# A change to a kernel

A Trainium2 kernel in raw Bass. Each change is traced through the code before it is run; then its result is given, and at the end why.

## The inputs

From the reference program:

~~~python
kernel_name = 'mk_gnn_resnorm_d2_gnn_r8_fd6dff'
_drawn_inputs = setup_inputs
def setup_inputs(seed: int=0):
    np.random.seed(seed)
    _w = jnp.asarray
    def _rec_inputs():
        import jax
        import jax.numpy as jnp
        _gk = jax.random.key(seed)
        x = -0.0009044 + 1 * jax.random.normal(jax.random.fold_in(_gk, 1), (12500, 16), jnp.float32)
        src = jax.random.randint(jax.random.fold_in(_gk, 2), (400000,), 0, 12500, jnp.int32)
        dst = jax.random.randint(jax.random.fold_in(_gk, 3), (400000,), 0, 12500, jnp.int32)
        _o = jnp.argsort(dst, stable=True)
        src = src[_o]
        dst = dst[_o]
        edge_attr_16 = 0.000189758 + 1.00013 * jax.random.normal(jax.random.fold_in(_gk, 11), (400000, 16), jnp.float32)
        edge_attr_2 = jax.random.uniform(jax.random.fold_in(_gk, 12), (400000, 2), jnp.float32, 0.0, 1)
        return (x, src, dst, edge_attr_16, edge_attr_2)
    x, src, dst, edge_attr_16, edge_attr_2 = _rec_inputs()
    def _L0_gnn_setup():
        import jax, jax.numpy as jnp
        import numpy as np
        N_NODES = 12500
        N_EDGES = 400000
        N_CH = 16
        DT_MIN, DT_MAX = (0.01, 2.0)
        EPS = 1e-06
        key = jax.random.key(seed)
        k1, k2, k3 = jax.random.split(key, 3)
        u = jax.random.normal(k1, (N_NODES, N_CH), dtype=jnp.float32)
        edge_index = jax.random.randint(k2, (2, N_EDGES), 0, N_NODES, dtype=jnp.int64)
        edge_attr = jax.random.uniform(k3, (N_EDGES, 2), dtype=jnp.float32)
        dt = jnp.full((1,), 0.2, dtype=jnp.float32)
        g = jnp.full((1,), 9.81, dtype=jnp.float32)
        return {'u': u, 'edge_index': edge_index, 'edge_attr': edge_attr, 'dt': dt, 'g': g}
    _L0_gnn_all = _L0_gnn_setup()
    _L0_gnn_in = {k: v for k, v in _L0_gnn_all.items() if k in ('dt', 'g')}
    del _L0_gnn_all
    def _L1_gnn_setup():
        import jax, jax.numpy as jnp
        import numpy as np
        N_NODES = 12500
        N_EDGES = 400000
        D_FEAT = 16
        key = jax.random.key(seed)
        k1, k2, k3 = jax.random.split(key, 3)
        x = jax.random.normal(k1, (N_NODES, D_FEAT), dtype=jnp.float32)
        edge_index = jax.random.randint(k2, (2, N_EDGES), 0, N_NODES, dtype=jnp.int64)
        edge_attr = jax.random.normal(k3, (N_EDGES, D_FEAT), dtype=jnp.float32)
        return {'x': x, 'edge_index': edge_index, 'edge_attr': edge_attr}
    _L1_gnn_all = _L1_gnn_setup()
    _L1_gnn_in = {k: v for k, v in _L1_gnn_all.items() if k in ()}
    del _L1_gnn_all
    return {'x': x, 'src': src, 'dst': dst, 'edge_attr_16': edge_attr_16, 'edge_attr_2': edge_attr_2, 'L0_gnn_dt': _L0_gnn_in['dt'], 'L0_gnn_g': _L0_gnn_in['g']}
def setup_inputs(seed=0):
    import zlib
    import numpy as np
    out = dict(_drawn_inputs(seed))
    spreads = {}
    factors = {}
    for name, (base, spread) in spreads.items():
        noise = np.random.default_rng([zlib.crc32(name.encode()), seed]).standard_normal(out[name].shape)
        drawn = base * np.exp(spread * noise) if base else spread * noise
        out[name] = jnp.asarray(drawn.astype(out[name].dtype))
    for name, factor in factors.items():
        out[name] = (out[name] * factor).astype(out[name].dtype)
    return out
~~~

## The kernel

This version passes the check below. Parts that the changes do not touch are left out, as marked.

~~~python
import concourse.bass as bass
from concourse import mybir
from contextlib import ExitStack
def gnn_kernel(nc, x, src, dst, edge_attr_16, edge_attr_2, dt_in, g_in, out):
    f32, bf16, f16, i32 = mybir.dt.float32, mybir.dt.bfloat16, mybir.dt.float16, mybir.dt.int32
    ALU = mybir.AluOpType
    ACT = mybir.ActivationFunctionType
    AX = mybir.AxisListType.X
    ds = bass.ds
    P = 128
    NODES, F = x.shape
    EDGES = src.shape[0]
    J = 25
    CH = P * J
    C = EDGES // CH
    assert C * CH == EDGES and C % 2 == 1 and C <= P and C >= 7
    LO = P // F
    HI = -(-NODES // LO)
    HB = -(-HI // 32) * 8
    HCOL = 4 * HB
    WIN = 112
    SPL = 3
    HLV = 2
    V = 2 * F + 2
    ONE = V - 1
    PADN = NODES + 140
    XR = 125
    XC = NODES // XR
    HT = -(-HI // P)
    FULLH = NODES // LO // P
    SIXTEENS = XR // 16 * 16
    RING, LEAD = 13, 12
    assert XR == C
    assert NODES <= 1 << 14 and WIN == 16 * 7
    EPS = 1e-5
    xparts_d = nc.dram_tensor("xparts_d", [PADN, SPL * F], bf16, kind="Internal").ap()
    rel_d = nc.dram_tensor("rel_d", [C, CH], f16, kind="Internal").ap()
# ... lines 38 to 42 left out
    with ctx:
        def sb(name, shape, dt):
            return ctx.enter_context(nc.sbuf_tensor(name, shape, dt))
        def pb(name, shape, dt):
            return ctx.enter_context(nc.psum_tensor(name, shape, dt))
        def sem(name):
            return ctx.enter_context(nc.semaphore(name))
        src_i = sb("src_i", [P, 2, J], i32)
        dst_i = sb("dst_i", [P, 2, J], i32)
        a2 = sb("a2", [P, 2, J * 2], f32)
        a16 = sb("a16", [P, 2, J * F], f32)
        x_src = sb("x_src", [P, 2, J * F], f32)
        xwin = sb("xwin", [P, SPL * F], bf16)
# ... lines 56 to 65 left out
        lo_i = sb("lo_i", [P, J], i32)
        hi_i = sb("hi_i", [P, J], i32)
        hi_f = sb("hi_f", [P, 2, J], f32)
        lo_hot = sb("lo_hot", [P, J, LO], f16)
        SPREAD = J * HLV * LO * F
        spread_lo = sb("spread_lo", [P, SPREAD + J * LO * F], f16)
        lo_rows = spread_lo[:, SPREAD:].rearrange("p (j l f) -> p j l f", l=LO, f=F)
        dx = sb("dx", [P, J], f32)
        w = sb("w", [P, J], f32)
        x_dst = sb("x_dst", [P, J, F], f32)
        x_dst_more = sb("x_dst_more", [P, J, F], f32)
        left = sb("left", [P, J, ONE], f32)
        pay = sb("pay", [P, J, F + 1], f32)
        parts = sb("parts", [P, J, SPL, V], bf16)
        halves = sb("halves", [P, J, HLV, F], f16)
        spread = spread_lo[:, 0:SPREAD].rearrange("p (j k l f) -> p j k l f", j=J, k=HLV, l=LO)
        fin_mem = sb("fin_mem", [P, HT * LO * V + 5 * HT * LO], f32)
        top = sb("top", [P, J], f32)
        scale = sb("scale", [P, 2, J], f32)
        unscale = sb("unscale", [P, J], f32)
        scaled = sb("scaled", [P, J, F], f32)
        hi_hot = sb("hi_hot", [P, RING, HCOL], bf16)
        dst_sum = sb("dst_sum", [P, PADN], f32)
        col_h = sb("col_h", [P, HCOL], f16)
        col_i = sb("col_i", [P, P], i32)
        col_f = sb("col_f", [P, P], f32)
        row_i = sb("row_i", [P, 1], i32)
        row_f = sb("row_f", [P, 1], f32)
        row_neg = sb("row_neg", [P, 1], f32)
        ident = sb("ident", [P, P], f32)
        ident_b = sb("ident_b", [P, P], bf16)
        x_fin = sb("x_fin", [P, HT, P], f32)
        before = sb("before", [P, P], f32)
# ... lines 99 to 104 left out
        base_all = sb("base_all", [P, P], f32)
        base_tab = sb("base_tab", [1, P], i32)
        more_tab = sb("more_tab", [1, P], i32)
        stage_tab = sb("stage_tab", [1, (C + 1) * 4], i32)
        gdt = sb("gdt", [P, 4], f32)
        ps_src = pb("ps_src", [P, 4, 512], f32)
        ps_x = pb("ps_x", [P, 3, 512], f32)
        ps_w = pb("ps_w", [P, 512], f32)
        PER = 10
        TPB = 512 * 4 // (P * 2)
        turned = ps_x[:, :, :].rearrange("p q n -> p (q n)").bitcast(bf16).rearrange("p (j e) -> p j e", e=P)
        turned_last = ps_w[:, 0:P // 2].bitcast(bf16)
        further_node = fin_mem[:, :].bitcast(bf16)[:, 0:J * P].rearrange("p (j e) -> p j e", e=P)
        x_rows = dst_sum[0:XR, 0:XC * F]
        x_rest = dst_sum[0:XR, XC * F:2 * XC * F].rearrange("p (n f) -> p n f", f=F)
        CLEAR = (2 * XC * F, 2 * XC * F + CH)
        dst_all = dst_sum[0:C, CLEAR[0]:CLEAR[1]].bitcast(i32)
        x_split = spread[:, :, :, :, :].rearrange("p j k l f -> p (j k l f)").bitcast(bf16)[0:XR, 0:XC * SPL * F] \
            .rearrange("p (n k f) -> p n k f", k=SPL, f=F)
# ... lines 124 to 137 left out
        dve_step = sem("dve_step")
# ... lines 139 to 149 left out
        dst_rel_ready = sem("dst_rel_ready")
# ... lines 151 to 156 left out
        slope_ready = sem("slope_ready")
        attr0_ready = sem("attr0_ready")
        attr_left_ready = sem("attr_left_ready")
        attr1_ready = sem("attr1_ready")
        pay_ready = sem("pay_ready")
        lo_ready = sem("lo_ready")
        lo_rows_ready = sem("lo_rows_ready")
        part0_ready = sem("part0_ready")
        left_ready = sem("left_ready")
        part1_ready = sem("part1_ready")
        parts_ready = sem("parts_ready")
        scaled_ready = sem("scaled_ready")
# ... lines 169 to 171 left out
        win_added = sem("win_added")
# ... lines 173 to 200 left out
        PAIRS = (C - 3) // 2
        def bc(ap, axis, n):
            u = ap.unsqueeze(axis)
            shape = list(u.shape)
            shape[axis] = n
            return u.to_broadcast(shape)
        def later(base, g, first):
            return nc.s_assert_within(base + (g - first + 1) * WIN, 0, NODES - 1,
                                      skip_runtime_bounds_check_because="windows are counted up to the one that holds the greatest dst")
        def further_span(eng, c):
            return nc.values_load_multi_w_load_instructions(more_tab[0:1, ds(c, 2)], engines=[eng.engine], min_val=0, max_val=C * (NODES // WIN))[1]
        def further_in(eng, span, body):
            first, last = span
            with eng.If(last > first):
                with eng.Fori(first, last) as g:
                    body(g, first)
        HALF = LO // 2
        turned_src = ps_src[:, :, :].rearrange("p q (h m) -> p (q h) m", m=P)
        def fin_bank(h, half):
            return [ps_x[:, 0, :], ps_x[:, 1, :], ps_x[:, 2, :], ps_w][h % 2 * 2 + half]
        big = fin_mem
        NF = HT * P
# ... lines 223 to 229 left out
        stat = big[:, HT * LO * V:HT * LO * V + 5 * HT * LO]
        H2 = HT // 2
        def stats(q, i=None):
            lo, hi = {None: (0, HT), 0: (0, H2), 1: (H2, HT)}[i]
            return stat[:, q * HT * LO + lo * LO:q * HT * LO + hi * LO]
        assert H2 <= 8 and HT - H2 <= 8
        TURN_AT, PART_AT = 3, 7
        TAIL = NODES * F - FULLH * P * P
        TROW, TCOL = TAIL // P, TAIL % P
        SUM_AT, ROWS_AT = 11, 0
        FIVES = J // 5
        EARLY = 3
        LATE_AT = {2: 1, 3: 1, 8: 2}
        PIECES = {2: ["x_of_dst"], 3: ["x_in", "rel2"], 4: ["dst_hot"], 5: ["diff"], 6: ["attr_left", "dst_hot"], 7: ["pay", "lo"],
                  8: ["dst_hot"], 9: ["scale", "dst_hot"], 10: ["scaled", "attr_parts"], 11: ["left", "dst_hot"], 12: ["parts"], 14: ["dst_rel"],
                  15: ["spread"], 16: ["spread"], 18: ["spread"], 19: ["spread"], 22: ["spread"], 23: ["spread"], 24: ["slope"]}
        FIRST_PIECES = {0: ["dst_rel", "slope"]}
        SECOND_PIECES = {0: ["attr_left", "rel2"] + ["dst_hot"] * 5 + ["attr_parts", "dst_rel", "x_of_dst", "x_in", "lo", "diff", "pay", "scale", "scaled", "left", "parts",
                            "slope"] + ["spread"] * 6}
        FIRST_HALF = ["dst_rel", "slope"]
        A_STEPS, B_STEPS, W_STEPS = 2, 19, 1
        NSTEP = A_STEPS + B_STEPS + W_STEPS
        HOTS_FREE, HOTS_READY = 5, 2
        def slot(j):
            return j % RING
        @block.sync
        def _(sp):
            def load_src(c, b):
                sp.dma_start(src_i[:, b, :], src_v[ds(c, 1), :, :].rearrange("o p j -> (o p) j")).then_inc(src_loaded[b], 16)
            def load_dst(c, b):
                sp.dma_start(dst_i[:, b, :], dst_v[ds(c, 1), :, :].rearrange("o p j -> (o p) j")).then_inc(dst_loaded[b], 16)
            def load_a2(c, b):
                sp.dma_start(a2[:, b, :], a2_v[ds(c, 1), :, :].rearrange("o p j -> (o p) j")).then_inc(a2_loaded[b], 16)
            def load_a16(c, b):
                sp.dma_start(a16[:, b, :], a16_v[ds(c, 1), :, :].rearrange("o p j -> (o p) j")).then_inc(a16_loaded[b], 16)
            def load_rel(c):
                sp.dma_start(rel_all[:, :, :].rearrange("p j e -> p (j e)"), rel_d[ds(c, 1), :].to_broadcast([P, CH])).then_inc(rel_loaded, 16)
            def load_window(c):
                base = sp.value_load(base_tab[0:1, ds(c, 1)], min_val=0, max_val=NODES - 1)
                sp.dma_start(xwin[0:WIN, :], xparts_d[ds(base, WIN), :]).then_inc(win_loaded, 16)
# ... lines 270 to 288 left out
            def reload_src(n, b):
                sp.wait_ge(pay_ready if isinstance(n, int) and n == 0 else lo_ready, n + 1)
                load_src(n + 2, b)
            def reload_edges(m, b):
                sp.wait_ge(dst_rel_ready, m + 1)
                load_dst(m + 2, b)
                sp.wait_ge(x_dst_ready, m + 1)
                load_window(m + 1)
                sp.wait_ge(node_diff_ready, m + 2)
                sp.sem_inc(rel_begun, 1)
                load_rel(m + 2)
                sp.wait_ge(slope_ready, m + 1)
                load_a2(m + 2, b)
                sp.wait_ge(attr_left_ready, m + 1)
                load_a16(m + 2, b)
# ... lines 304 to 336 left out
        def _(pool):
# ... lines 338 to 354 left out
            AHEAD, GROUP = 10, 5
# ... lines 356 to 362 left out
            nc.gpsimd.tensor_tensor(attr.rearrange("p h (l f) -> p (h l) f", f=F),
                                    sum_f.rearrange("p h l v -> p (h l) v")[:, :, F + 1:2 * F + 1],
                                    bc(stat[:, 2 * HT * LO:3 * HT * LO], 2, F), ALU.mult).then_inc(attr_ready, 1)
        @block.scalar
        def _(act):
# ... lines 368 to 372 left out
            act.wait_ge(x_loaded, 32)
            nc.scalar.copy(x_split[:, :, 0, :], x_rows.rearrange("p (n f) -> p n f", f=F)).then_inc(xpart0_ready, 1)
            act.wait_ge(xrest_ready, 1)
            nc.scalar.copy(x_split[:, :, 1, :], x_rest).then_inc(xpart1_ready, 1)
            act.wait_ge(zeros_ready, 1)
            act.dma_start(xparts_d[NODES:NODES + P, :], zeros[:, 0:SPL * F]).then_inc(xparts_stored, 16)
# ... lines 379 to 381 left out
            act.dma_start(xparts_rows[SIXTEENS:XR, :], split_rows[SIXTEENS:XR, :]).then_inc(xparts_stored, 16)
            nc.scalar.copy(dst_sum[:, 0:CLEAR[0]], zeros[:, 0:1].to_broadcast([P, CLEAR[0]])).then_inc(sums_clear, 1)
            nc.scalar.copy(dst_sum[:, CLEAR[1]:PADN], zeros[:, 0:1].to_broadcast([P, PADN - CLEAR[1]])).then_inc(sums_clear, 1)
            act.wait_ge(dst_max_ready, 1)
            nc.scalar.copy(dst_sum[:, CLEAR[0]:CLEAR[1]], zeros[:, 0:1].to_broadcast([P, CH])).then_inc(sums_clear, 1)
            def take_turned():
                for q in range(3):
                    nc.scalar.copy(further_node[0:WIN, q * TPB:(q + 1) * TPB, :], turned[0:WIN, q * TPB:(q + 1) * TPB, :])
                return nc.scalar.copy(further_node[0:WIN, J - 1, :], turned_last[0:WIN, :])
            def further_rows(n):
                base = act.value_load(base_tab[0:1, ds(n, 1)], min_val=0, max_val=NODES - 1)
                span = further_span(act, n)
                def more(g, first):
                    act.wait_ge(more_x, g + 1)
                    act.dma_start(xwin_more[0:WIN, :], xparts_d[ds(later(base, g, first), WIN), :]).then_inc(more_loaded, 16)
                    act.wait_ge(more_turned, g + 1)
                    take_turned().then_inc(more_evac, 1)
                further_in(act, span, more)
            def finish(n, k, b, first=False):
                further_rows(n)
                if not first:
                    attr_parts(n, k, b)
                if isinstance(n, int) and n == 0:
                    act.wait_ge(lo_ready, 1)
                    nc.scalar.copy(lo_rows[:, :, :, :], bc(lo_hot[:, :, :], 3, F)).then_inc(lo_rows_ready, 1)
                act.wait_ge(pay_ready, n + 1)
                nc.scalar.copy(parts[:, :, 0, 0:F + 1], pay[:, :, :]).then_inc(part0_ready, 1)
                act.wait_ge(scaled_ready, n + 1)
                if not (isinstance(n, int) and n == 0):
                    act.wait_ge(spread_ready, n * FIVES)
                nc.scalar.copy(halves[:, :, 0, :], scaled[:, :, :]).then_inc(half0_ready, 1)
                act.wait_ge(left_ready, n + 1)
                nc.scalar.copy(parts[:, :, 1, 0:F + 1], left[:, :, 0:F + 1]).then_inc(part1_ready, 1)
                if not (isinstance(n, int) and n == 0):
                    act.wait_ge(lo_ready, n + 1)
                    nc.scalar.copy(lo_rows[:, :, :, :], bc(lo_hot[:, :, :], 3, F)).then_inc(lo_rows_ready, 1)
            def attr_parts(m, k, b, first=False):
                act.wait_ge(a16_loaded[b], k * 16 + 16)
                if not first:
                    act.wait_ge(window_done, m)
                nc.scalar.copy(parts[:, :, 0, F + 1:2 * F + 1], a16[:, b, :].rearrange("p (j f) -> p j f", f=F)).then_inc(attr0_ready, 1)
                act.wait_ge(attr_left_ready, m + 1)
                nc.scalar.copy(parts[:, :, 1, F + 1:2 * F + 1], left[:, :, F + 1:2 * F + 1]).then_inc(attr1_ready, 1)
            def node_hot(m, b):
                act.wait_ge(rel_loaded, m * 16 + 16)
                if not (isinstance(m, int) and m == 0):
                    act.wait_ge(x_dst_ready, m)
                nc.scalar.activation(node_of_dst[:, :, :], rel_all[:, :, :], ACT.Abs, bias=row_neg[:, 0:1], scale=1.0).then_inc(node_diff_ready, 1)
                act.wait_ge(node_diff_ready, m + 1)
                nc.scalar.activation(node_of_dst[:, :, :], node_of_dst[:, :, :], ACT.Relu, bias=ones[:, 0:1], scale=-1.0).then_inc(node_hot_ready, 1)
            act.wait_ge(row_neg_ready, 1)
            node_hot(0, 0)
# ... lines 434 to 452 left out
            for q in (0, 2):
                nc.scalar.copy(src_t[:, q * HB:(q + 1) * HB], ps_src[:, q, 0:HB]).then_inc(src_in[0], 1)
            def half(t, i):
                return t[:, 0:H2, :] if i == 0 else t[:, H2:HT, :]
# ... lines 457 to 464 left out
        def _(pe):
            pe.wait_ge(tab_sum, 1)
            nc.tensor.matmul(ps_w[0:1, 0:C], lim[0:C, 0:1], ident[0:C, 0:C], start=True, stop=True)
            nc.tensor.matmul(ps_w[0:1, P:P + C + 1], more_f[0:C, :], before[0:C, 0:C + 1], start=True, stop=True)
            nc.tensor.matmul(ps_w[:, 2 * P:2 * P + C], ones[0:C, :], base_diag[0:C, 0:C], start=True, stop=True).then_inc(tab_sum, 1)
            pe.wait_ge(gi_done, 3)
            for q in range(4):
                nc.tensor.matmul(ps_src[:, q, 0:HB], zeros[:, :], col_h[:, q * HB:(q + 1) * HB], start=True, stop=False)
            def turn(hots):
                for j in range(J):
                    last = nc.tensor.transpose(turned[0:WIN, j, :] if j < 3 * TPB else turned_last[0:WIN, :], hots[:, j, :], ident_b[:, :])
                return last
            def take_row(nodes, window, j):
                return nc.tensor.matmul(ps_x[:, j // PER, (j % PER) * SPL * F:(j % PER + 1) * SPL * F],
                                        nodes[0:WIN, j, :], window, start=True, stop=True)
            def take_rows(nodes, window):
                for j in range(J):
                    last = take_row(nodes, window, j)
                return last
            def take_sum(hots, j):
                return nc.tensor.matmul(ps_w[0:SPL * V, 0:WIN], parts[:, j, :, :].rearrange("p k v -> p (k v)"),
                                        hots[:, j, :], start=(j == 0), stop=(j == J - 1))
            def sums(hots):
                for j in range(J):
                    last = take_sum(hots, j)
                return last
            def x_of_dst(m):
                pe.wait_ge(win_loaded, m * 16 + 16)
                pe.wait_ge(node_hot_ready, m + 1)
                take_rows(node_of_dst, xwin[0:WIN, :]).then_inc(x_dst_ready, 1)
            def further_rows(n):
                span = further_span(pe, n)
                def more(g, first):
                    pe.wait_ge(more_hot, g + 1)
                    turn(more_node).then_inc(more_turned, 1)
                    pe.wait_ge(more_loaded, g * 16 + 16)
                    pe.wait_ge(more_evac, g + 1)
                    take_rows(further_node, xwin_more[0:WIN, :]).then_inc(more_x, 1)
                further_in(pe, span, more)
                return span
            def window_sums(n, span, first=False):
                pe.wait_ge(dst_hot_ready, n + 1)
                pe.wait_ge(parts_ready, n + 1)
                if not first:
                    pe.wait_ge(win_added, n)
                sums(dst_of_node).then_inc(win_sum_ready, 1)
                further_sums(span)
            def further_sums(span):
                def more(g, first):
                    pe.wait_ge(more_dhot, g + 1)
                    sums(more_node).then_inc(more_sum, 1)
                further_in(pe, span, more)
            def first_matmul(out_bank, weights, moving, stop):
                return nc.tensor.matmul(out_bank, weights, moving, start=False, stop=stop)
            def matmul_again(out_bank, weights, moving, stop):
                return nc.tensor.add_instruction(mybir.InstMatmult(
                    name=nc.get_next_instruction_name(), engine=pe.engine, start_tensor_calc=False, stop_tensor_calc=stop,
                    tile_size=(P, P), tile_position=(0, 0), ldweights=False,
                    ins=[pe.lower_ap(moving), pe.lower_ap(weights)], outs=[pe.lower_ap(out_bank)]))
            def tile(c, j, stop, does_sums, does_rows):
                if j % HOTS_READY == 0:
                    pe.wait_ge(hi_hot_ready, c * J + j + min(HOTS_READY, J - j))
                for k in range(HLV):
                    weights = spread[:, j, k, :, :].rearrange("p l f -> p (l f)")
                    for q in range(4):
                        last = (matmul_again if q else first_matmul)(ps_src[:, q, 0:HB], weights, hi_hot[:, slot(j), q * HB:(q + 1) * HB],
                                                                     stop and k == HLV - 1)
                    if k == HLV - 1:
                        last.then_inc(hi_hot_free, 1)
                    first, count = (0, 1) if k == 0 else (1, 2)
                    for s in range((j - SUM_AT) * 3 + first, (j - SUM_AT) * 3 + first + count):
                        if does_sums and 0 <= s < J:
                            one = take_sum(dst_of_node, s)
                            if s == J - 1:
                                one.then_inc(win_sum_ready, 1)
                    r = (j - ROWS_AT) * 2 + k
                    if does_rows and 0 <= r < J:
                        one = take_row(node_of_dst, xwin[0:WIN, :], r)
                        if r == J - 1:
                            one.then_inc(x_dst_ready, 1)
            def turn_sums(h):
                n = min(P, HCOL - h * P)
                if h == 0:
                    pe.wait_ge(win_added, C)
                if h >= 2:
                    pe.wait_ge(fin_free, h - 1)
                for l in range(LO):
                    last = nc.tensor.transpose(fin_bank(h, l // HALF)[0:n, (l % HALF) * SPL * V:(l % HALF + 1) * SPL * V],
                                               dst_sum[0:SPL * V, h * P * LO + l:h * P * LO + l + (n - 1) * LO + 1:LO],
                                               ident[0:SPL * V, 0:SPL * V])
                last.then_inc(fin_dst, 1)
            def stage(c, finish, begin):
                if finish:
                    span = further_rows(c + 1)
                for j in range(J):
                    if j % 5 == 0:
                        pe.wait_ge(spread_ready, c * FIVES + (j // 5 + 1))
                    if j == SUM_AT and finish:
                        pe.wait_ge(dst_hot_ready, c + 2)
                        pe.wait_ge(parts_ready, c + 2)
                        pe.wait_ge(win_added, c + 1)
                    if j == ROWS_AT and begin:
                        pe.wait_ge(win_loaded, c * 16 + 48)
                        pe.wait_ge(node_hot_ready, c + 3)
                        pe.wait_ge(x_dst_added, c + 2)
                    tile(c, j, not finish and j == J - 1, finish, begin)
                    if j == SUM_AT + (J - 1) // 3 and finish:
                        further_sums(span)
                    if not finish and 0 <= j - TURN_AT < HT:
                        turn_sums(j - TURN_AT)
            pe.wait_ge(tables_ready, 1)
            x_of_dst(0)
            span = further_rows(0)
            pe.wait_ge(x_dst_added, 1)
            x_of_dst(1)
            window_sums(0, span, first=True)
            with pe.Fori(0, C - 2) as i:
                stage(i, True, True)
            stage(C - 2, True, False)
            stage(C - 1, False, False)
            nc.tensor.matmul(ps_w[0:1, 0:1], ident[:, 0:1], ident[:, 0:1], start=True, stop=True).then_inc(src_done, 1)
            for h in range(HT):
                n = min(P, HCOL - h * P)
                q = (h * P + n - 1) // HB
# ... lines 589 to 593 left out
        def _(dve):
            v = nc.vector
            count = [0]
            def step(ins):
                count[0] += 1
                ins.then_inc(dve_step, 1)
            def settle(base=0):
                dve.wait_ge(dve_step, base + count[0])
# ... lines 602 to 609 left out
            v.memset(more_rel[:, :], 0.0).then_inc(more_b, 1)
            step(v.memset(parts[:, :, :, :], 0.0))
            dve.wait_ge(gi_done, 3)
            step(v.tensor_copy(col_f[:, :], col_i[:, :]))
            step(v.tensor_copy(row_f[:, :], row_i[:, :]))
            v.tensor_scalar(row_neg[:, :], row_i[:, :], -1.0, None, ALU.mult).then_inc(row_neg_ready, 1)
            settle()
            step(v.memset(lim[:, 3:4], EPS))
# ... lines 618 to 624 left out
            dve.wait_ge(xpart0_ready, 1)
            v.tensor_tensor(x_rest, xr, x_split[:, :, 0, :], ALU.subtract).then_inc(xrest_ready, 1)
            dve.wait_ge(dst_all_loaded, 32)
            step(v.tensor_reduce(lim[0:C, 0:1], dst_all, AX, ALU.min))
            dve.wait_ge(xrest_ready, 1)
            dve.wait_ge(xpart1_ready, 1)
            v.tensor_tensor(x_split[:, :, 2, :], x_rest, x_split[:, :, 1, :], ALU.subtract).then_inc(xparts_ready, 1)
            settle()
            v.tensor_scalar(rel_split.rearrange("c (j p) -> c j p", p=P), dst_all.rearrange("c (p j) -> c j p", j=J),
                            lim[0:C, 0:1], None, ALU.subtract).then_inc(rel_ready, 1)
            v.tensor_reduce(lim[0:C, 1:2], dst_all, AX, ALU.max).then_inc(dst_max_ready, 1)
            dve.wait_ge(dst_max_ready, 1)
# ... lines 637 to 646 left out
            dve.wait_ge(tab_sum, 2)
            step(v.tensor_copy(base_tab[0:1, 0:C], ps_w[0:1, 0:C]))
            step(v.tensor_copy(more_tab[0:1, 0:C + 1], ps_w[0:1, P:P + C + 1]))
            settle()
            v.tensor_copy(base_all[:, 0:C], ps_w[:, 2 * P:2 * P + C]).then_inc(tables_ready, 1)
            dve.wait_ge(tables_ready, 1)
            by_stage = stage_tab[:, :].rearrange("o (s q) -> o q s", q=4)
# ... lines 654 to 659 left out
            def x_dst_add(out_t):
                for q in range(3):
                    n = min(PER, J - q * PER)
                    yield v.tensor_reduce(out_t[:, q * PER:q * PER + n, :],
                                          ps_x[:, q, 0:n * SPL * F].rearrange("p (j k f) -> p j f k", k=SPL, f=F), AX, ALU.add)
            done = {}
            def load_stage(s):
                before_last, last, after, base = nc.values_load_multi_w_load_instructions(
                    stage_tab[0:1, ds(s * 4, 4)], engines=[dve.engine], min_val=0, max_val=max(C * (NODES // WIN), NODES - 1))[1]
                done["window"] = (before_last, last)
                done["span"] = (last, after)
                done["base"] = base
            def finish(n, k, b, piece, base_step):
                def settle_here(mark=None):
                    dve.wait_ge(dve_step, base_step + (count[0] if mark is None else done[mark]))
                if piece == "x_of_dst":
                    if isinstance(n, int) and n == 0:
                        load_stage(n)
                    span = done["span"]
                    dve.wait_ge(x_dst_ready, n + 1)
                    dve.wait_ge(dst_rel_ready, n + 1)
                    for ins in x_dst_add(x_dst):
                        step(ins)
                    if "window_rel" in done:
                        settle_here("window_rel")
                    step(v.tensor_scalar(more_rel[:, :], dst_rel[:, b, :], 0.0, None, ALU.add))
                    done["x"] = count[0]
                    def more(g, first):
                        settle_here()
                        dve.wait_ge(more_a, g * 5 + 1)
                        v.tensor_scalar(more_rel[:, :], more_rel[:, :], float(-WIN), None, ALU.add).then_inc(more_a, 1)
                        dve.wait_ge(more_a, g * 5 + 2)
                        v.tensor_tensor(more_node[:, :, :], bc(more_rel[:, :], 2, WIN), bc(col_f[:, 0:WIN], 1, J), ALU.is_equal).then_inc(more_hot, 1)
                        dve.wait_ge(more_x, g + 2)
                        for ins in x_dst_add(x_dst_more):
                            ins.then_inc(more_a, 1)
                        dve.wait_ge(more_a, g * 5 + 5)
                        v.tensor_tensor(x_dst[:, :, :], x_dst[:, :, :], x_dst_more[:, :, :], ALU.add).then_inc(more_a, 1)
                    further_in(dve, span, more)
                if piece == "attr_parts":
                    dve.wait_ge(attr_left_ready, n + 1)
                    dve.wait_ge(attr1_ready, n + 1)
                    v.tensor_tensor(parts[:, :, 2, F + 1:2 * F + 1], left[:, :, F + 1:2 * F + 1], parts[:, :, 1, F + 1:2 * F + 1], ALU.subtract)
                if piece == "lo":
                    if isinstance(n, int) and n == 0:
                        dve.wait_ge(src_loaded[0], 16)
                    step(v.tensor_single_scalar(lo_i[:, :], src_i[:, b, :], LO - 1, ALU.bitwise_and))
                    step(v.tensor_single_scalar(hi_i[:, :], src_i[:, b, :], LO.bit_length() - 1, ALU.logical_shift_right))
                    settle_here()
                    step(v.tensor_copy(hi_f[:, b, :], hi_i[:, :]))
                    v.tensor_tensor(lo_hot[:, :, :], bc(lo_i[:, :], 2, LO), bc(col_i[:, 0:LO], 1, J), ALU.is_equal).then_inc(lo_ready, 1)
                if piece == "x_in":
                    settle_here("x")
                    dve.wait_ge(more_a, done["span"][1] * 5 + 1)
                    dve.sem_inc(x_dst_added, 1)
                if piece == "diff":
                    dve.wait_ge(gathered[b], (k + 1) * 16 * J)
                    xs = x_src[:, b, :].rearrange("p (j f) -> p j f", f=F)
                    step(v.tensor_tensor(x_dst[:, :, :], x_dst[:, :, :], xs, ALU.subtract))
                if piece == "pay":
                    settle_here()
                    v.tensor_tensor(pay[:, :, 0:F], x_dst[:, :, :], bc(w[:, :], 2, F), ALU.mult).then_inc(pay_ready, 1)
                if piece == "scale":
                    dve.wait_ge(pay_ready, n + 1)
                    step(v.tensor_reduce(top[:, :], pay[:, :, 0:F], AX, ALU.max, apply_absolute_value=True))
                    settle_here()
                    step(v.tensor_single_scalar(top[:, :].bitcast(i32), top[:, :].bitcast(i32), 0x7F800000, ALU.bitwise_and))
                    settle_here()
                    step(v.tensor_scalar(top[:, :].bitcast(i32), top[:, :].bitcast(i32), float(15 << 23), None, ALU.max))
                    settle_here()
                    step(v.tensor_scalar(unscale[:, :].bitcast(i32), top[:, :].bitcast(i32), -1.0, float(268 << 23), ALU.mult, ALU.add))
                    done["unscale"] = count[0]
                    step(v.tensor_scalar(scale[:, b, :].bitcast(i32), top[:, :].bitcast(i32), float(-(14 << 23)), None, ALU.add))
                if piece == "scaled":
                    settle_here("unscale")
                    v.tensor_tensor(scaled[:, :, :], pay[:, :, 0:F], bc(unscale[:, :], 2, F), ALU.mult).then_inc(scaled_ready, 1)
                if piece == "left":
                    dve.wait_ge(part0_ready, n + 1)
                    v.tensor_tensor(left[:, :, 0:F + 1], pay[:, :, :], parts[:, :, 0, 0:F + 1], ALU.subtract).then_inc(left_ready, 1)
                if piece == "parts":
                    dve.wait_ge(scaled_ready, n + 1)
                    dve.wait_ge(half0_ready, n + 1)
                    step(v.tensor_tensor(halves[:, :, 1, :], scaled[:, :, :], halves[:, :, 0, :], ALU.subtract))
                    done["half1"] = count[0]
                    dve.wait_ge(left_ready, n + 1)
                    dve.wait_ge(part1_ready, n + 1)
                    v.tensor_tensor(parts[:, :, 2, 0:F + 1], left[:, :, 0:F + 1], parts[:, :, 1, 0:F + 1], ALU.subtract).then_inc(parts_ready, 1)
                if piece == "rel2":
                    dve.wait_ge(dst_rel_ready, n + 1)
                    step(v.tensor_copy(dst_rel2[:, :, :], bc(dst_rel[:, b, :], 2, 2)))
                    done["rel2"] = count[0]
                if piece == "dst_hot":
                    at = done.setdefault(piece, 0)
                    done[piece] += 1
                    five = slice(at * 5, at * 5 + 5)
                    if at == 0:
                        settle_here("rel2")
                        if not (isinstance(n, int) and n == 0):
                            dve.wait_ge(win_sum_ready, n)
                    ins = v.tensor_tensor(dst_of_node[:, five, :].rearrange("p j (n t) -> p j n t", t=2),
                                          bc(col_h[:, 0:WIN].rearrange("p (n t) -> p n t", t=2), 1, 5),
                                          bc(dst_rel2[:, five, :], 2, WIN // 2), ALU.is_equal)
                    if at == FIVES - 1:
                        ins.then_inc(dst_hot_ready, 1)
                    else:
                        step(ins)
                if piece == "spread":
                    at = done.setdefault(piece, 0)
                    done[piece] += 1
                    if at == 0:
                        settle_here("half1")
                        dve.wait_ge(lo_rows_ready, n + 1)
                    spread_half(n, at // 2, at % 2)
                if piece == "attr_left":
                    attr_left(n, b)
            def attr_left(m, b):
                dve.wait_ge(attr0_ready, m + 1)
                v.tensor_tensor(left[:, :, F + 1:2 * F + 1], a16[:, b, :].rearrange("p (j f) -> p j f", f=F),
                                parts[:, :, 0, F + 1:2 * F + 1], ALU.subtract).then_inc(attr_left_ready, 1)
            def add_window(n, b, base_step):
                span = done["window"]
                base = nc.s_assert_within(done["base"], 0, NODES - 1,
                                          skip_runtime_bounds_check_because="it is the least dst of a chunk")
                dve.wait_ge(win_sum_ready, n + 1)
                if not (isinstance(n, int) and n == 0):
                    dve.wait_ge(win_added, n)
                win = dst_sum[0:SPL * V, ds(base, WIN)]
                v.tensor_tensor(win, win, ps_w[0:SPL * V, 0:WIN], ALU.add).then_inc(win_added, 1)
                step(v.tensor_scalar(more_rel[:, :], dst_rel[:, b, :], 0.0, None, ALU.add))
                def more(g, first):
                    dve.wait_ge(dve_step, base_step + count[0])
                    dve.wait_ge(win_added, n + 1)
                    dve.wait_ge(more_b, g * 2 + 1)
                    v.tensor_scalar(more_rel[:, :], more_rel[:, :], float(-WIN), None, ALU.add).then_inc(more_b, 1)
                    dve.wait_ge(more_b, g * 2 + 2)
                    v.tensor_tensor(more_node[:, :, :], bc(more_rel[:, :], 2, WIN), bc(col_f[:, 0:WIN], 1, J), ALU.is_equal).then_inc(more_dhot, 1)
                    dve.wait_ge(more_sum, g + 1)
                    wn = dst_sum[0:SPL * V, ds(later(base, g, first), WIN)]
                    v.tensor_tensor(wn, wn, ps_w[0:SPL * V, 0:WIN], ALU.add).then_inc(more_b, 1)
                further_in(dve, span, more)
                dve.wait_ge(more_b, span[1] * 2 + 1)
                dve.sem_inc(window_done, 1)
            def spread_half(n, five, q):
                if q == 0 and isinstance(n, int) and n == 0:
                    dve.wait_ge(xparts_stored, 64)
                elif q == 0:
                    dve.wait_ge(hi_hot_free, n * J + (five * 5 + 5 + LEAD - J))
                tiles = slice(five * 5, five * 5 + 5)
                ins = v.tensor_tensor(spread[:, tiles, q, :, :], lo_rows[:, tiles, :, :], bc(halves[:, tiles, q, :], 2, LO), ALU.mult)
                if q == HLV - 1:
                    ins.then_inc(spread_ready, 1)
            def begin(m, k, b, piece, base_step):
                if piece == "dst_rel":
                    dve.wait_ge(dst_loaded[b], k * 16 + 16)
                    v.tensor_scalar(dst_rel[:, b, :], dst_i[:, b, :], base_all[:, ds(m, 1)], None, ALU.subtract).then_inc(dst_rel_ready, 1)
                if piece == "slope":
                    dve.wait_ge(a2_loaded[b], k * 16 + 16)
                    step(v.tensor_scalar(dx[:, :], a2[:, b, 0:2 * J:2], 1e-6, None, ALU.max))
                    dve.wait_ge(dve_step, base_step + count[0])
                    step(v.reciprocal(w[:, :], dx[:, :]))
                    dve.wait_ge(dve_step, base_step + count[0])
                    v.tensor_tensor(pay[:, :, F], a2[:, b, 1:2 * J:2], w[:, :], ALU.mult).then_inc(slope_ready, 1)
            def one_hot(c, b, j):
                if j % HOTS_FREE == 0:
                    dve.wait_ge(hi_hot_free, c * J + j + min(HOTS_FREE, J - j))
                v.tensor_scalar(hi_hot[:, slot(j), :], col_h[:, :], hi_f[:, b, j:j + 1], scale[:, b, j:j + 1],
                                ALU.is_equal, ALU.mult).then_inc(hi_hot_ready, 1)
            def late(c, j):
                for _ in range(LATE_AT.get(j, 0)):
                    at = done.setdefault("late", 0)
                    done["late"] += 1
                    spread_half(c, EARLY + at // 2, at % 2)
            def steps_before(c):
                return start + A_STEPS + (A_STEPS + B_STEPS) + c * NSTEP
            def stage(c, b, k_next, k_later, tiles, does_begin, base_step, pieces=PIECES):
                count[0] = 0
# ... lines 836 to 841 left out
                for j in range(J):
# ... lines 843 to 845 left out
                    for piece in pieces.get(j, []):
                        if piece in FIRST_HALF:
                            if does_begin:
                                begin(c + 2, k_later, b, piece, base_step)
                        else:
                            finish(c + 1, k_next, 1 - b, piece, base_step)
            stage(-2, 0, 0, 0, False, True, start, FIRST_PIECES)
            dve.wait_ge(sums_clear, 3)
            stage(-1, 1, 0, 0, False, True, start + A_STEPS, SECOND_PIECES)
            with dve.Fori(0, PAIRS) as i:
                stage(i * 2, 0, i, i + 1, True, True, steps_before(i * 2))
                assert count[0] == NSTEP, count
                stage(i * 2 + 1, 1, i + 1, i + 1, True, True, steps_before(i * 2 + 1))
            stage(C - 3, 0, PAIRS, PAIRS + 1, True, True, steps_before(C - 3))
# ... lines 860 to 862 left out
            def fstep(ins):
                fin[0] += 1
                ins.then_inc(dve_step, 1)
            def fsettle():
                dve.wait_ge(dve_step, fin_base + fin[0])
            def op(ins):
                fstep(ins)
                fsettle()
            def part_sums(h):
                n = min(P, HCOL - h * P)
                dve.wait_ge(fin_dst, h + 1)
                for half in range(2):
                    last_add = v.tensor_reduce(sum_f[0:n, h, half * HALF:(half + 1) * HALF, :],
                                               fin_bank(h, half)[0:n, 0:HALF * SPL * V].rearrange("p (l k v) -> p l v k", k=SPL, v=V),
                                               AX, ALU.add)
                    fstep(last_add) if half == 0 else last_add.then_inc(fin_free, 1)
# ... lines 879 to 894 left out
            G = HT * LO
            nodes = lambda t: t.rearrange("p h (l f) -> p (h l) f", f=F)
            sums = sum_f.rearrange("p h l v -> p (h l) v")
            def blocks(t, i):
                return nodes(t if i is None else t[:, 0:H2, :] if i == 0 else t[:, H2:HT, :])
# ... lines 900 to 922 left out
            for n in range(2):
# ... lines 924 to 927 left out
                for i in range(2):
                    op(v.tensor_reduce(stats(3, i), blocks(u_all, i), AX, ALU.add))
                    op(v.tensor_scalar(stats(3, i), stats(3, i), 1.0 / F, None, ALU.mult))
                    v.tensor_tensor(blocks(u_all, i), blocks(u_all, i), bc(stats(3, i), 2, F), ALU.subtract).then_inc(centred, 1)
                for i in range(2):
                    dve.wait_ge(squared, n * 2 + i + 1)
# ... lines 934 to 939 left out
_INS = ['x', 'src', 'dst', 'edge_attr_16', 'edge_attr_2', 'L0_gnn_dt', 'L0_gnn_g']
def kernel(**inputs):
# ... lines 942 to 947 left out
    for name in _INS:
        a = _np.ascontiguousarray(inputs[name])
        arrays[f"in_{name}_dram"] = a
        args.append(nc.dram_tensor(f"in_{name}_dram", a.shape, _mybir.dt.from_np(a.dtype), kind="ExternalInput").ap())
    out = nc.dram_tensor("out_0_dram", inputs['x'].shape, _mybir.dt.float32, kind="ExternalOutput").ap()
# ... lines 953 to 956 left out
~~~

## The check

Each version is built for the chip and then run in the instruction-level simulator with its race detector on. The run must end, and the outputs must be finite and agree with the reference within bounds. A version can fail by a data race, a semaphore race, a deadlock, NaN or inf, wrong values, a read of memory that it has not written, or a refusal by the build. The simulator fills memory that was never written with NaN and refuses most reads of bytes that still belong to an earlier tile.

## Change 1, to the kernel above

~~~diff
--- before.py
+++ after.py
@@ -72,10 +72,9 @@
         lo_rows = spread_lo[:, SPREAD:].rearrange("p (j l f) -> p j l f", l=LO, f=F)
         dx = sb("dx", [P, J], f32)
         w = sb("w", [P, J], f32)
-        x_dst = sb("x_dst", [P, J, F], f32)
         x_dst_more = sb("x_dst_more", [P, J, F], f32)
-        left = sb("left", [P, J, ONE], f32)
-        pay = sb("pay", [P, J, F + 1], f32)
+        attr_rest = sb("attr_rest", [P, J, F], f32)
+        slope = sb("slope", [P, J], f32)
         parts = sb("parts", [P, J, SPL, V], bf16)
         halves = sb("halves", [P, J, HLV, F], f16)
         spread = spread_lo[:, 0:SPREAD].rearrange("p (j k l f) -> p j k l f", j=J, k=HLV, l=LO)
@@ -83,7 +82,6 @@
         top = sb("top", [P, J], f32)
         scale = sb("scale", [P, 2, J], f32)
         unscale = sb("unscale", [P, J], f32)
-        scaled = sb("scaled", [P, J, F], f32)
         hi_hot = sb("hi_hot", [P, RING, HCOL], bf16)
         dst_sum = sb("dst_sum", [P, PADN], f32)
         col_h = sb("col_h", [P, HCOL], f16)
@@ -111,6 +109,12 @@
         ps_x = pb("ps_x", [P, 3, 512], f32)
         ps_w = pb("ps_w", [P, 512], f32)
         PER = 10
+        PAY0 = P // 2
+        assert PAY0 + J * (F + 1) <= 512
+        pay = ps_w[:, PAY0:PAY0 + J * (F + 1)].rearrange("p (j v) -> p j v", v=F + 1)
+        x_dst = pay[:, :, 0:F]
+        scaled = ps_x[:, 1, 0:J * F].rearrange("p (j f) -> p j f", f=F)
+        left = ps_x[:, 2, 0:J * (F + 1)].rearrange("p (j v) -> p j v", v=F + 1)
         TPB = 512 * 4 // (P * 2)
         turned = ps_x[:, :, :].rearrange("p q n -> p (q n)").bitcast(bf16).rearrange("p (j e) -> p j e", e=P)
         turned_last = ps_w[:, 0:P // 2].bitcast(bf16)
@@ -236,7 +240,8 @@
         TURN_AT, PART_AT = 3, 7
         TAIL = NODES * F - FULLH * P * P
         TROW, TCOL = TAIL // P, TAIL % P
-        SUM_AT, ROWS_AT = 11, 0
+        SUM_AT, ROWS_AT = 11, 4
+        BANK_AT = ROWS_AT + PER // 2
         FIVES = J // 5
         EARLY = 3
         LATE_AT = {2: 1, 3: 1, 8: 2}
@@ -247,7 +252,7 @@
         SECOND_PIECES = {0: ["attr_left", "rel2"] + ["dst_hot"] * 5 + ["attr_parts", "dst_rel", "x_of_dst", "x_in", "lo", "diff", "pay", "scale", "scaled", "left", "parts",
                             "slope"] + ["spread"] * 6}
         FIRST_HALF = ["dst_rel", "slope"]
-        A_STEPS, B_STEPS, W_STEPS = 2, 19, 1
+        A_STEPS, B_STEPS, W_STEPS = 2, 20, 1
         NSTEP = A_STEPS + B_STEPS + W_STEPS
         HOTS_FREE, HOTS_READY = 5, 2
         def slot(j):
@@ -411,7 +416,7 @@
                     act.wait_ge(spread_ready, n * FIVES)
                 nc.scalar.copy(halves[:, :, 0, :], scaled[:, :, :]).then_inc(half0_ready, 1)
                 act.wait_ge(left_ready, n + 1)
-                nc.scalar.copy(parts[:, :, 1, 0:F + 1], left[:, :, 0:F + 1]).then_inc(part1_ready, 1)
+                nc.scalar.copy(parts[:, :, 1, 0:F + 1], left[:, :, :]).then_inc(part1_ready, 1)
                 if not (isinstance(n, int) and n == 0):
                     act.wait_ge(lo_ready, n + 1)
                     nc.scalar.copy(lo_rows[:, :, :, :], bc(lo_hot[:, :, :], 3, F)).then_inc(lo_rows_ready, 1)
@@ -421,7 +426,7 @@
                     act.wait_ge(window_done, m)
                 nc.scalar.copy(parts[:, :, 0, F + 1:2 * F + 1], a16[:, b, :].rearrange("p (j f) -> p j f", f=F)).then_inc(attr0_ready, 1)
                 act.wait_ge(attr_left_ready, m + 1)
-                nc.scalar.copy(parts[:, :, 1, F + 1:2 * F + 1], left[:, :, F + 1:2 * F + 1]).then_inc(attr1_ready, 1)
+                nc.scalar.copy(parts[:, :, 1, F + 1:2 * F + 1], attr_rest[:, :, :]).then_inc(attr1_ready, 1)
             def node_hot(m, b):
                 act.wait_ge(rel_loaded, m * 16 + 16)
                 if not (isinstance(m, int) and m == 0):
@@ -567,6 +572,8 @@
                         pe.wait_ge(win_loaded, c * 16 + 48)
                         pe.wait_ge(node_hot_ready, c + 3)
                         pe.wait_ge(x_dst_added, c + 2)
+                    if j == BANK_AT and begin:
+                        pe.wait_ge(parts_ready, c + 2)
                     tile(c, j, not finish and j == J - 1, finish, begin)
                     if j == SUM_AT + (J - 1) // 3 and finish:
                         further_sums(span)
@@ -576,6 +583,7 @@
             x_of_dst(0)
             span = further_rows(0)
             pe.wait_ge(x_dst_added, 1)
+            pe.wait_ge(parts_ready, 1)
             x_of_dst(1)
             window_sums(0, span, first=True)
             with pe.Fori(0, C - 2) as i:
@@ -699,7 +707,7 @@
                 if piece == "attr_parts":
                     dve.wait_ge(attr_left_ready, n + 1)
                     dve.wait_ge(attr1_ready, n + 1)
-                    v.tensor_tensor(parts[:, :, 2, F + 1:2 * F + 1], left[:, :, F + 1:2 * F + 1], parts[:, :, 1, F + 1:2 * F + 1], ALU.subtract)
+                    v.tensor_tensor(parts[:, :, 2, F + 1:2 * F + 1], attr_rest[:, :, :], parts[:, :, 1, F + 1:2 * F + 1], ALU.subtract)
                 if piece == "lo":
                     if isinstance(n, int) and n == 0:
                         dve.wait_ge(src_loaded[0], 16)
@@ -713,14 +721,16 @@
                     dve.wait_ge(more_a, done["span"][1] * 5 + 1)
                     dve.sem_inc(x_dst_added, 1)
                 if piece == "diff":
+                    dve.wait_ge(slope_ready, n + 1)
+                    step(v.tensor_copy(pay[:, :, F], slope[:, :]))
                     dve.wait_ge(gathered[b], (k + 1) * 16 * J)
                     xs = x_src[:, b, :].rearrange("p (j f) -> p j f", f=F)
                     step(v.tensor_tensor(x_dst[:, :, :], x_dst[:, :, :], xs, ALU.subtract))
                 if piece == "pay":
                     settle_here()
-                    v.tensor_tensor(pay[:, :, 0:F], x_dst[:, :, :], bc(w[:, :], 2, F), ALU.mult).then_inc(pay_ready, 1)
+                    v.tensor_tensor(pay[:, :, 0:F], x_dst, bc(w[:, :], 2, F), ALU.mult).then_inc(pay_ready, 1)
                 if piece == "scale":
-                    dve.wait_ge(pay_ready, n + 1)
+                    dve.wait_ge(part0_ready, n + 1)
                     step(v.tensor_reduce(top[:, :], pay[:, :, 0:F], AX, ALU.max, apply_absolute_value=True))
                     settle_here()
                     step(v.tensor_single_scalar(top[:, :].bitcast(i32), top[:, :].bitcast(i32), 0x7F800000, ALU.bitwise_and))
@@ -732,18 +742,19 @@
                     step(v.tensor_scalar(scale[:, b, :].bitcast(i32), top[:, :].bitcast(i32), float(-(14 << 23)), None, ALU.add))
                 if piece == "scaled":
                     settle_here("unscale")
-                    v.tensor_tensor(scaled[:, :, :], pay[:, :, 0:F], bc(unscale[:, :], 2, F), ALU.mult).then_inc(scaled_ready, 1)
+                    v.tensor_tensor(scaled, pay[:, :, 0:F], bc(unscale[:, :], 2, F), ALU.mult).then_inc(scaled_ready, 1)
                 if piece == "left":
                     dve.wait_ge(part0_ready, n + 1)
-                    v.tensor_tensor(left[:, :, 0:F + 1], pay[:, :, :], parts[:, :, 0, 0:F + 1], ALU.subtract).then_inc(left_ready, 1)
+                    v.tensor_tensor(left, pay, parts[:, :, 0, 0:F + 1], ALU.subtract).then_inc(left_ready, 1)
                 if piece == "parts":
                     dve.wait_ge(scaled_ready, n + 1)
                     dve.wait_ge(half0_ready, n + 1)
-                    step(v.tensor_tensor(halves[:, :, 1, :], scaled[:, :, :], halves[:, :, 0, :], ALU.subtract))
+                    step(v.tensor_tensor(halves[:, :, 1, :], scaled, halves[:, :, 0, :], ALU.subtract))
                     done["half1"] = count[0]
+                    settle_here()
                     dve.wait_ge(left_ready, n + 1)
                     dve.wait_ge(part1_ready, n + 1)
-                    v.tensor_tensor(parts[:, :, 2, 0:F + 1], left[:, :, 0:F + 1], parts[:, :, 1, 0:F + 1], ALU.subtract).then_inc(parts_ready, 1)
+                    v.tensor_tensor(parts[:, :, 2, 0:F + 1], left, parts[:, :, 1, 0:F + 1], ALU.subtract).then_inc(parts_ready, 1)
                 if piece == "rel2":
                     dve.wait_ge(dst_rel_ready, n + 1)
                     step(v.tensor_copy(dst_rel2[:, :, :], bc(dst_rel[:, b, :], 2, 2)))
@@ -774,7 +785,7 @@
                     attr_left(n, b)
             def attr_left(m, b):
                 dve.wait_ge(attr0_ready, m + 1)
-                v.tensor_tensor(left[:, :, F + 1:2 * F + 1], a16[:, b, :].rearrange("p (j f) -> p j f", f=F),
+                v.tensor_tensor(attr_rest[:, :, :], a16[:, b, :].rearrange("p (j f) -> p j f", f=F),
                                 parts[:, :, 0, F + 1:2 * F + 1], ALU.subtract).then_inc(attr_left_ready, 1)
             def add_window(n, b, base_step):
                 span = done["window"]
@@ -818,7 +829,7 @@
                     dve.wait_ge(dve_step, base_step + count[0])
                     step(v.reciprocal(w[:, :], dx[:, :]))
                     dve.wait_ge(dve_step, base_step + count[0])
-                    v.tensor_tensor(pay[:, :, F], a2[:, b, 1:2 * J:2], w[:, :], ALU.mult).then_inc(slope_ready, 1)
+                    v.tensor_tensor(slope[:, :], a2[:, b, 1:2 * J:2], w[:, :], ALU.mult).then_inc(slope_ready, 1)
             def one_hot(c, b, j):
                 if j % HOTS_FREE == 0:
                     dve.wait_ge(hi_hot_free, c * J + j + min(HOTS_FREE, J - j))
~~~

### Trace

1. Hunks. Constants: J=25, F=16, V=34, SPL·V=102, WIN=112, PER=10.
- `x_dst`, `left`, `pay`, `scaled` leave SBUF; SBUF `attr_rest` [P,25,16] and `slope` [P,25] are added.
- New PSUM views: `pay` = `ps_w` columns 64..488; `x_dst` = `pay[:, :, 0:F]`; `scaled` = `ps_x` bank 1, columns 0..399; `left` = `ps_x` bank 2, columns 0..424.
- `ROWS_AT` 0→4, `BANK_AT` = 9; `B_STEPS` 19→20.
- ACT: part 1 copies read `left` (PSUM) and `attr_rest`.
- PE: `parts_ready >= c+2` at j=9; `parts_ready >= 1` before `x_of_dst(1)`.
- DVE: "attr_parts" reads `attr_rest`; "diff" gains a `slope_ready` wait and a copy `slope`→`pay[:, :, F]`; "scale" waits `part0_ready`; "scaled", "left", "parts" use the views; "parts" gains `settle_here()`; `attr_left` writes `attr_rest`; "slope" writes `slope`.

2. Space and count. 64+425 = 489 ≤ 512; no new PSUM tensor; SBUF shrinks. Steps in `finish`: x_of_dst 4, rel2 1, dst_hot 4, lo 3, diff 2, scale 5, parts 1 = 20, equal to `B_STEPS`. NSTEP = 23 = 2+20+1.

3. Operand legality. The DVE writes to the new PSUM views are f32, a 4-byte dtype as the Trainium skill, PSUM — Partial Sum Buffer, requires; it also allows VectorE one tensor input from PSUM. "diff": `x_dst` PSUM, `xs` SBUF. "pay": `x_dst` and `w`. "scaled": `pay` and `unscale`. "left": `pay` and `parts`. "parts": `scaled`/`left` with `halves`/`parts`. `more`: `x_dst` with SBUF `x_dst_more`. One PSUM input each. The printed GpSimd line touches none of these names.

4. First writes. `slope` for chunk 0 is written in stage -2 with `slope_ready` → 1, and "diff" n=0 waits 1. The "slope" piece of stage c writes chunk c+2 at j=24, after "diff" at j=5 read chunk c+1; `settle_here()` in "pay" completes that copy. `attr_rest` is written by `attr_left` before ACT (`attr_left_ready`) and DVE read it. Its next write waits `attr0_ready`, which ACT raises after the previous `attr1` copy in its FIFO queue, and "attr_parts" has already waited `attr1_ready`.

5. Overlap of `pay` with the sums. `take_sum` writes `ps_w[0:102, 0:112]`; `pay` starts at column 64, so columns 64..111 are shared bytes. Does PE overwrite a live `pay`? Sums of chunk n wait `parts_ready >= n+1` (j=11, or `window_sums`). Readers of `pay`: ACT part0 (`part0_ready`, waited in "scale"), reduce (stepped, settled), "scaled" (`scaled_ready`, waited in "parts"), "left" (`left_ready`, waited in "parts"). All complete before `parts_ready` rises. `start=(j == 0)` makes the first matmul overwrite, so DVE's data is not accumulated onto.

6. The other direction: `x_dst_add(x_dst)` for n=c+1, at j=2 of DVE stage c, writes over the sums of chunk c. Has `add_window(c)` finished reading them? The call of `add_window` is in stage's left-out lines. The printed lines place it: `done["window"]` = (before_last, last) beside `done["span"]` = (last, after) pairs window c with rows c+1; `settle_here("window_rel")` in "x_of_dst" refers to the `more_rel` step of `add_window`; and ACT's `attr_parts(c+1)` needs `window_done >= c+1` before "attr_left" at j=6. So it precedes j=2 of stage c.

7. Order inside "x_of_dst". The sequence is: wait `x_dst_ready`, wait `dst_rel_ready`, three reduces writing `ps_w` columns 64 onward, and only then `settle_here("window_rel")`. Neither wait concerns `win_added`. The add `tensor_tensor(win, win, ps_w[0:102, 0:112])` increments `win_added`; `dve.wait_ge(more_b, span[1]*2+1)` covers the further adds only, and the `win_added >= n+1` wait lies inside `more`, which runs only with further windows. A chunk of 3200 sorted edges spans about 100 nodes, under 112, so `more` is normally skipped. This is a same-engine write after read: DVE is strict FIFO, the add reads its 112 columns as a stream, and `one_hot` instructions lie between. Before that, `late(c, 2)` and semaphore waits on PE occur. Is there a chain? `x_dst_ready >= c+2` comes from PE stage c-1 at j=16 (r=24 = (16-4)·2), before the sums end at j=19; it gives nothing. PE sums are ordered before the reduces, since `add_window` waited `win_sum_ready >= c+1`. The read of the add against the reduce's write has only queue order; the Trainium skill warns about same-engine read after write and does not say write after read is unsafe.

8. Rows against `scaled` and `left`. PE stage c writes rows of chunk c+2: r = (j-4)·2+k. j=4..8 gives r=0..9, bank 0; j=9 gives r=10, bank 1, behind `parts_ready >= c+2`; r=20..24 go to bank 2 later. `parts_ready` follows `half0_ready`, the settled half-1 step and `part1_ready`, so chunk c+1's `scaled` and `left` are finished. Conversely "scaled" n writes bank 1 after the reduces of chunk n, settled in "x_in". At c=0: `parts_ready >= 2`; at c=122, 124; stages 123 and 124 have `begin` false.

9. Cross-engine bank sharing. Bank `ps_w`: ACT part0 read after `pay_ready`; DVE's next `ps_w` access waits `part0_ready`. Between them DVE runs "lo", "dst_hot", `one_hot` and `late`, all SBUF. Bank 1: DVE writes `scaled`, ACT reads after `scaled_ready`, DVE reads after `half0_ready`. Meanwhile "left" touches `ps_w` and bank 2. ACT reads bank 2 after `left_ready` while DVE reads bank 1; DVE reads bank 2 after `part1_ready`. PE in that time writes `ps_src` and bank 0. No two engines share a bank.

10. Further windows. `turn` writes all of `ps_x` and `ps_w` columns 0..63 after `more_hot`, while `x_dst` sits in columns 64+. `more` begins with `settle_here()`, so the reduces are complete. The add into `x_dst` follows `more_x`, hence `more_evac`; the next `more_hot` follows `more_a >= g*5+1`. Transposes leave columns 64+ intact. `turn` for chunk c+1 follows `add_window(c)`'s settled steps. `further_sums` follows `parts_ready`.

11. Deadlock. Prologue: `parts_ready >= 1` needs stage -1: "attr_left" (first `attr_parts`), "x_of_dst" (`x_dst_ready` 1 from `x_of_dst(0)`), gathers, ACT `finish(0)`. ACT's ordering of `node_hot(1)` is left out; it waits `rel_loaded >= 32`, `x_dst_ready >= 1` and its own `node_diff_ready >= 2`. Loop: PE at j=9 waits `parts_ready >= c+2`, raised at DVE j=12. DVE `one_hot` at j=10 waits `hi_hot_free >= cJ+15`; with LEAD 12 credits that is 3 PE tiles, available at j=9. ACT's `spread_ready >= 5n` comes from `late` by j=8, whose `hi_hot_free` waits need tiles of the earlier stage plus LEAD-J offsets: five=4 gives cJ+12. The old wait at j=11 moves two tiles earlier and no printed DVE wait before j=12 needs tile 9. PE rows end at j=16, releasing `node_hot` and `load_window` later but without a cycle, as the window for c+3 is needed at j=4 of the next stage.

12. Epilogue. `turn_sums` waits `win_added >= C`; `pay` is no longer used then.

13. Weighing. Every cross-engine pair on the new views closes on a printed wait. The riskiest access is the reduce into `x_dst` over `ps_w` columns 64..111 after `add_window`'s read: PE is excluded by `dve.wait_ge(win_sum_ready, n + 1)`, while the DVE read rests on queue order and the left-out placement. A race report there remains possible, but a pass is forecast.

Verdict before the run: it passes the check (chance of passing: 62 in 100).

### Result

The version failed with a data race.

~~~text
RaceCondition: Single-core race (core 0)
WRITE(ps_w) without proper synchronization with prior op READ(ps_w) which is DVE instruction #79, but this WRITE is only synchronized with DVE instructions through #71.
Prior Instruction I-3122 : DVE TensorTensor out=[dt.float32@dst_sum_set:R[DVE_tmp_3125][[12640, 102], [1, 112]]] in=[dt.float32@dst_sum_set:R[DVE_tmp_3125][[12640, 102], [1, 112]], dt.float32@ps_w_set:[[512, 102], [1, 112]]] op=AluOpType.add  update:S[win_added]++1
Current Instruction I-3191 : DVE TensorReduce wait:S[dst_rel_ready]>=R[DVE_tmp_3187] out=[dt.float32@ps_w_set+64:[[512, 128], [17, 10], [1, 16]]] in=[dt.float32@ps_x_set:[[1536, 128], [48, 10], [1, 16], [16, 3]]] op=AluOpType.add axis=AxisListType.X  update:S[dve_step]++1
~~~

## Trying a fix

Step 7 names this pair: I-3122, read #79, is the add over `ps_w` columns 0..111; I-3191 is the first reduce, from column 64, synchronized only through #71. `win_added >= n` must precede the reduces; this semaphore marks the reader itself. Chunk 0 has no predecessor.

~~~diff
--- before.py
+++ after.py
@@ -687,4 +687,6 @@
                     dve.wait_ge(x_dst_ready, n + 1)
                     dve.wait_ge(dst_rel_ready, n + 1)
+                    if not (isinstance(n, int) and n == 0):
+                        dve.wait_ge(win_added, n)
                     for ins in x_dst_add(x_dst):
                         step(ins)
~~~

`add_window(n-1)` raises `win_added` to n when its read completes, so all three reduces start after it. The add is already issued on the same queue, which excludes a new deadlock, and no step is added, so `B_STEPS` stays 20. The other PSUM views are reused behind settled steps or `parts_ready` through PE. A second fault hidden by the early stop, in the loop or the left-out epilogue, is the remaining risk. Chance of passing: 83 in 100.

The patched version passed the check.

The passing run reports no race on the shared `ps_w` bytes; the patched version was not run on a chip. The patch cures the fault by waiting for the reader's own increment. It keeps the whole change. Moving `settle_here("window_rel")` above the reduces might also order them; that was not run, and its mark is set in left-out lines.

## Why change 1 failed

A DVE write that reuses bytes needs a semaphore chain from the last read of them, or an explicit drain, even when DVE issues both. The race message shows that the two DVE instructions here lacked such an order. In the original kernel `x_dst` was its own SBUF tensor, so the waits for `x_dst_ready` and `dst_rel_ready` were enough before the reduces. Harm on a chip is unclear: the Trainium skill, VectorE: DVE Perf Modes, measures a stale read after write between consecutive ops.

The trace in hindsight. Step 7 named the exact pair and found no wait on `win_added`. It then closed on "does not say write after read is unsafe", which is no evidence that the access is ordered. Step 13 left the access resting "on queue order" and still forecast a pass. FIFO issue was taken as completion order. The printed code showed otherwise: `add_window` itself waits `dve.wait_ge(win_added, n)` between its own DVE adds, and `settle_here` orders DVE steps throughout.

One claim is unsupported rather than false: step 7 cites `late(c, 2)` "before that" and `one_hot` instructions between the add and the reduce, but both calls are left out.

To carry over. When a buffer is moved onto bytes that another value already uses, check that every write of the new value is ordered by a semaphore chain or an explicit drain after all reads of the old value; a wait on the last reader's own increment, as in the patch, is one such chain. Do this even when reader and writer run on the same engine.
